# Layer-0 attention output turned by DMA transpose in fp16 halves instead of on TensorE, with a retuned slot schedule

A Trainium2 kernel in raw Bass, reviewed for correctness before it was run.

## The reference

~~~python
import numpy as np
import jax
import jax.numpy as jnp
def _softmax(x, axis=-1):
    return jax.nn.softmax(x, axis=axis)
def _gelu(x):
    return jax.nn.gelu(x, approximate=True)
def _silu(x):
    return jax.nn.silu(x)
def _sigmoid(x):
    return jax.nn.sigmoid(x)
def _layernorm(x, axis=-1, eps=1e-05):
    m = jnp.mean(x, axis=axis, keepdims=True)
    v = jnp.var(x, axis=axis, keepdims=True)
    return (x - m) / jnp.sqrt(v + eps)
def _scatter_add(tgt, idx, src, axis=0):
    return tgt.at[idx].add(src)
def _segment_sum(src, seg, n):
    return jax.ops.segment_sum(src, seg, n)
kernel_name = 'mk_adj_preln_d2_adj_r2_5cc257'
def setup_inputs(seed: int=0):
    np.random.seed(seed)
    _w = jnp.asarray
    def _rec_inputs():
        import jax
        import jax.numpy as jnp
        _gk = jax.random.key(seed)
        x = -0.0001538 + 1 * jax.random.normal(jax.random.fold_in(_gk, 1), (128, 128, 384), jnp.float32)
        _a = jax.random.bernoulli(jax.random.fold_in(_gk, 2), 0.125, (128, 128, 128))
        _a = jnp.logical_or(_a, jnp.swapaxes(_a, -1, -2))
        _a = jnp.logical_or(_a, jnp.eye(128, dtype=bool))
        _af = _a.astype(jnp.float32)
        _af = _af * jax.random.uniform(jax.random.fold_in(_gk, 3), (128, 128, 128), jnp.float32, 0.05, 0.999992)
        adj = _af
        return (x, adj)
    x, adj = _rec_inputs()
    def _L0_gnn_setup():
        import jax, jax.numpy as jnp
        import numpy as np
        B, N, D, H = (8, 512, 384, 12)
        HD = D // H
        def _split_heads(x):
            b, n, _ = x.shape
            return x.reshape(b, n, H, HD).transpose(0, 2, 1, 3)
        key = jax.random.key(seed)
        ks = jax.random.split(key, 10)
        input_graph = jax.random.normal(ks[0], (B, N, D), dtype=jnp.float32)
        u = jax.random.uniform(ks[1], (B, N, N), dtype=jnp.float32)
        keep = jax.random.uniform(ks[2], (B, N, N)) < 0.15
        adj = jnp.where(keep, u, 0.0)
        s = 1.0 / np.sqrt(D)
        Wq = jax.random.normal(ks[3], (D, D), dtype=jnp.float32) * s
        bq = jnp.zeros((D,), dtype=jnp.float32)
        Wk = jax.random.normal(ks[4], (D, D), dtype=jnp.float32) * s
        bk = jnp.zeros((D,), dtype=jnp.float32)
        Wv = jax.random.normal(ks[5], (D, D), dtype=jnp.float32) * s
        bv = jnp.zeros((D,), dtype=jnp.float32)
        beta = jnp.asarray(0.1, dtype=jnp.float32)
        return {'input_graph': input_graph, 'adj': adj, 'Wq': Wq, 'bq': bq, 'Wk': Wk, 'bk': bk, 'Wv': Wv, 'bv': bv, 'beta': beta}
    _L0_gnn_all = _L0_gnn_setup()
    _L0_gnn_in = {k: v for k, v in _L0_gnn_all.items() if k in ('Wq', 'bq', 'Wk', 'bk', 'Wv', 'bv', 'beta')}
    del _L0_gnn_all
    def _L1_gnn_setup():
        import jax, jax.numpy as jnp
        import numpy as np
        NUM_HEADS = 12
        HIDDEN = 384
        HEAD = HIDDEN // NUM_HEADS
        SCALE = HIDDEN ** (-0.5)
        key = jax.random.key(seed)
        ks = jax.random.split(key, 8)
        B, N = (16, 256)
        std = HIDDEN ** (-0.5)
        return {'x': jax.random.normal(ks[0], (B, N, HIDDEN), dtype=jnp.float32), 'encoding_bias': jax.random.normal(ks[1], (B, N, N), dtype=jnp.float32), 'Wq': jax.random.normal(ks[2], (HIDDEN, HIDDEN), dtype=jnp.float32) * std, 'Wk': jax.random.normal(ks[3], (HIDDEN, HIDDEN), dtype=jnp.float32) * std, 'Wv': jax.random.normal(ks[4], (HIDDEN, HIDDEN), dtype=jnp.float32) * std, 'bv': jax.random.normal(ks[5], (HIDDEN,), dtype=jnp.float32) * 0.01, 'Wo': jax.random.normal(ks[6], (HIDDEN, HIDDEN), dtype=jnp.float32) * std, 'bo': jax.random.normal(ks[7], (HIDDEN,), dtype=jnp.float32) * 0.01}
    _L1_gnn_all = _L1_gnn_setup()
    _L1_gnn_in = {k: v for k, v in _L1_gnn_all.items() if k in ('Wq', 'Wk', 'Wv', 'bv', 'Wo', 'bo')}
    del _L1_gnn_all
    return {'x': x, 'adj': adj, 'L0_gnn_Wq': _L0_gnn_in['Wq'], 'L0_gnn_bq': _L0_gnn_in['bq'], 'L0_gnn_Wk': _L0_gnn_in['Wk'], 'L0_gnn_bk': _L0_gnn_in['bk'], 'L0_gnn_Wv': _L0_gnn_in['Wv'], 'L0_gnn_bv': _L0_gnn_in['bv'], 'L0_gnn_beta': _L0_gnn_in['beta'], 'L1_gnn_Wq': _L1_gnn_in['Wq'], 'L1_gnn_Wk': _L1_gnn_in['Wk'], 'L1_gnn_Wv': _L1_gnn_in['Wv'], 'L1_gnn_bv': _L1_gnn_in['bv'], 'L1_gnn_Wo': _L1_gnn_in['Wo'], 'L1_gnn_bo': _L1_gnn_in['bo']}
def reference(x, adj, L0_gnn_Wq, L0_gnn_bq, L0_gnn_Wk, L0_gnn_bk, L0_gnn_Wv, L0_gnn_bv, L0_gnn_beta, L1_gnn_Wq, L1_gnn_Wk, L1_gnn_Wv, L1_gnn_bv, L1_gnn_Wo, L1_gnn_bo):
    import jax
    import jax.numpy as jnp
    def _L0_gnn_ref(input_graph, adj, Wq, bq, Wk, bk, Wv, bv, beta):
        import jax, jax.numpy as jnp
        import numpy as np
        B, N, D, H = (8, 512, 384, 12)
        HD = D // H
        def _split_heads(x):
            b, n, _ = x.shape
            return x.reshape(b, n, H, HD).transpose(0, 2, 1, 3)
        q = _split_heads(input_graph @ Wq + bq)
        k = _split_heads(input_graph @ Wk + bk)
        v = _split_heads(input_graph @ Wv + bv)
        scores = jnp.einsum('bhqd,bhkd->bhqk', q, k) / jnp.sqrt(jnp.asarray(HD, input_graph.dtype))
        adj_e = adj[:, None, :, :]
        scores = scores + beta * adj_e
        scores = jnp.where(adj_e > 0, scores, jnp.asarray(-9000000000000000.0, scores.dtype))
        probs = jax.nn.softmax(scores, axis=-1)
        out = jnp.einsum('bhqk,bhkd->bhqd', probs, v)
        return out.transpose(0, 2, 1, 3).reshape(input_graph.shape[0], input_graph.shape[1], D)
    def _L1_gnn_ref(x, encoding_bias, Wq, Wk, Wv, bv, Wo, bo):
        import jax, jax.numpy as jnp
        import numpy as np
        NUM_HEADS = 12
        HIDDEN = 384
        HEAD = HIDDEN // NUM_HEADS
        SCALE = HIDDEN ** (-0.5)
        B, N, _ = x.shape
        q = (x @ Wq.T).reshape(B, N, NUM_HEADS, HEAD)
        k = (x @ Wk.T).reshape(B, N, NUM_HEADS, HEAD)
        v = (x @ Wv.T + bv).reshape(B, N, NUM_HEADS, HEAD)
        a = jnp.einsum('bnhd,bmhd->bhnm', q, k) * SCALE + encoding_bias[:, None, :, :]
        pad_mask = jnp.all(a == 0, axis=-1)
        a = jnp.where(pad_mask[..., None], -jnp.inf, a)
        a = jax.nn.softmax(a, axis=-1)
        a = jnp.nan_to_num(a)
        o = jnp.einsum('bhnm,bmhd->bnhd', a, v).reshape(B, N, HIDDEN)
        return o @ Wo.T + bo
    h = jnp.maximum(_layernorm(x, axis=-1), 0.0)
    x = x + _L0_gnn_ref(h, adj, L0_gnn_Wq, L0_gnn_bq, L0_gnn_Wk, L0_gnn_bk, L0_gnn_Wv, L0_gnn_bv, L0_gnn_beta)
    h = jnp.maximum(_layernorm(x, axis=-1), 0.0)
    x = x + _L1_gnn_ref(h, adj, L1_gnn_Wq, L1_gnn_Wk, L1_gnn_Wv, L1_gnn_bv, L1_gnn_Wo, L1_gnn_bo)
    return x
_drawn_inputs = setup_inputs
def setup_inputs(seed=0):
    import zlib
    import numpy as np
    out = dict(_drawn_inputs(seed))
    spreads = {'L0_gnn_bq': (0.0, 0.8), 'L0_gnn_bk': (0.0, 0.8), 'L0_gnn_bv': (0.0, 0.1)}
    factors = {'L1_gnn_Wq': 8.0, 'L1_gnn_Wk': 8.0, 'L1_gnn_bv': 5.942, 'L1_gnn_bo': 6.558}
    for name, (base, spread) in spreads.items():
        noise = np.random.default_rng([zlib.crc32(name.encode()), seed]).standard_normal(out[name].shape)
        drawn = base * np.exp(spread * noise) if base else spread * noise
        out[name] = jnp.asarray(drawn.astype(out[name].dtype))
    for name, factor in factors.items():
        out[name] = (out[name] * factor).astype(out[name].dtype)
    return out
~~~

## The kernel before

This version passed the check below.

Parts that the change does not touch are left out, as marked.

~~~python
from contextlib import ExitStack
from itertools import count
import concourse.bass as bass
from concourse import mybir
F32 = mybir.dt.float32
F16 = mybir.dt.float16
ALU = mybir.AluOpType
ACT = mybir.ActivationFunctionType
AX = mybir.AxisListType
GRAPHS, NODES, DIM, HEADS = 128, 128, 384, 12
HEAD = DIM // HEADS
P = 128
KC = DIM // P
HC = P // HEAD
GROUP = 4
GROUPS = GRAPHS // GROUP
UNITS = 2 * GROUPS
TOK = GROUP * NODES
SLOTS = GROUP * KC
QK_JOBS = 2 * KC
JOBS = QK_JOBS + GROUP
STACK_DMAS = 6
WEIGHTS = 7
W_SCALE = 256.0
QK0_SCALE = 16.0
CARRIERS = 16
EPS = 1e-5
MASKED = -9000000000000000.0
HUGE = 3.0e38
SCALE = (float(HEAD) ** -0.5, float(DIM) ** -0.5)
SCORE0 = QK0_SCALE * QK0_SCALE / SCALE[0]
PROJ = (
    ((1, 0, 1), (1, 0, 2), (3, 3, 2), (4, 0, 2), (0, 0, 4), (8, 0, 0), (7, 2, 5), (0, 0, 0),
     (7, 7, 0), (4, 1, 0), (8, 3, 2), (0, 1, 12)),
    ((0, 6, 0), (2, 6, 0), (0, 7, 1), (7, 0, 5), (0, 4, 0), (9, 1, 6), (2, 2, 0), (1, 0, 2),
     (2, 7, 4), (0, 0, 2), (4, 0, 0), (7, 0, 3)),
)
PROJ_FIRST = ((0, 0, 0),) * 4 + ((4, 4, 3),) * 6 + ((4, 4, 4),) * 2
PROJ_LAST_QK = ((0, 4, 1), (1, 4, 0), (0, 4, 1), (4, 0, 1), (0, 4, 1), (5, 0, 1), (4, 1, 1), (2, 2, 1), (4, 4, 2),
                (2, 0, 0), (0, 0, 0), (0, 0, 0))
PROJ_LAST_V = ((0, 0, 5), (0, 0, 4), (0, 0, 0)) * GROUP
HIGH_AT = ((0, 1), (0, 1), (1, 0))
LOW_AT = ((0, 2), (0, 2), (1, 2))
MATMULS = 3 * KC
NORM_SLOTS = (0, 2, 3, 5)
STATS_AT = (0, 1)
MOMENTS_AT = (1, 1)
CENTRE_AT = (1, 2)
SPLIT_AT = (2, 0)
TURN_H_AT = (3, 1)
SCORES_AT = 4
INVERSE_AT = (2, 0)
WEIGH_AT = (2, 3)
TURN_INV_AT = (2, 3)
INV_T_AT = (2, 2)
O_T_AT = (3, 0)
O_NORM_AT = (3, 2)
O_HI_AT = (4, 0)
O_LO_AT = (3, 1)
TURN_ROWS_AT = (3, 4)
O_ROWS_AT = (4, 0)
X_MID_AT = (4, 1)
OUT_AT = (5, 1)
RESULT_AT = (6, 0)
STORE_AT = (9, 0)
KEEP_SLOTS = (3, 5, 7, 9)
NORM_SLOTS_FIRST = (0, 1, 2, 3)
SHARED_UNITS = 2
LOW_ROWS_AT = (3, 0)
LOAD_SLOTS = ({}, {}, {0: 3, 3: 4, 6: 5, 9: 6}, {})
HIGH_SLOTS = ({2: 0, 3: 1, 5: 2}, {}, {3: 3, 6: 4, 9: 5}, {0: 6})
LOW_SLOTS = ({4: 0, 6: 1, 8: 2}, {}, {4: 3, 7: 4, 10: 5}, {1: 6})
class Unit:
    def __init__(self, n, layer, group, half, parity, side, last):
        self.n, self.layer, self.group, self.half, self.parity = n, layer, group, half, parity
        self.side, self.last = side, last
FIRST_UNITS = ((0, 0), (0, 1), (0, 2), (1, 0), (1, 1))
LAST_UNITS = ((0, GROUPS - 2), (0, GROUPS - 1), (1, GROUPS - 3), (1, GROUPS - 2), (1, GROUPS - 1))
def layer_and_group(n):
    if n < len(FIRST_UNITS):
        return FIRST_UNITS[n]
    if n >= UNITS - len(LAST_UNITS):
        return LAST_UNITS[n - UNITS + len(LAST_UNITS)]
    return (0, (n + 1) // 2) if n % 2 else (1, n // 2 - 1)
def unit(n):
    layer, group = layer_and_group(n)
    return Unit(n, layer, group, n // 2, n % 2, group % 2, layer_and_group(n - 1) if n > 0 else None)
def loop_unit(i, k, off):
    if off % 2:
        group = (off + 1) // 2 + k
        return Unit(i * 2 + (2 * k + off), 0, i + group, i + (k + (off - 1) // 2), 1, (FIRST_LOOP + group) % 2,
                    (1, i + (group - 2)))
    group = off // 2 - 1 + k
    return Unit(i * 2 + (2 * k + off), 1, i + group, i + (k + off // 2), 0, (FIRST_LOOP + group) % 2,
                (0, i + (group + 1)))
class Phase:
    def __init__(self, attend=None, project=None, norm=None, tail=None, look=None, bias=None, keep=None,
                 weights=None, table=None, begin=0, norm_slots=NORM_SLOTS):
        self.attend, self.project, self.norm, self.tail = attend, project, norm, tail
        self.look, self.bias, self.keep, self.weights = look, bias, keep, weights
        self.table, self.begin, self.norm_slots = table, begin, norm_slots
    def counts(self):
        return self.table or PROJ[self.attend.layer]
    def part(self, s, r):
        if self.project is None:
            return []
        first = self.begin + sum(sum(c) for c in self.counts()[:s]) + sum(self.counts()[s][:r])
        return [divmod(m, MATMULS) for m in range(first, first + self.counts()[s][r])]
    def jobs_due(self, at, s, place):
        return [j for t in (s - 1, s) if 0 <= t < SLOTS for r in range(3) if at[r] == (s - t, place)
                for j, m in self.part(t, r) if m == MATMULS - 1]
FIRST_LOOP, LAST_LOOP, TURN = 3, GROUPS - 6, 12
def kept(g):
    return g, g % 2
def before():
    u = unit
    return [
        Phase(norm=u(0), weights=0, norm_slots=NORM_SLOTS_FIRST),
        Phase(project=u(0), norm=u(1), look=u(0), bias=0, weights=1, table=PROJ_FIRST, norm_slots=NORM_SLOTS_FIRST),
        Phase(attend=u(0), project=u(1), norm=u(2), look=u(1), bias=1, weights=2),
        Phase(tail=u(0), attend=u(1), project=u(2), norm=u(3), look=u(2), bias=2, keep=kept(0), weights=3),
        Phase(tail=u(1), attend=u(2), project=u(3), norm=u(4), look=u(3), bias=3, keep=kept(1)),
        Phase(tail=u(2), attend=u(3), project=u(4), norm=u(5), look=u(4)),
# ... lines 124 to 155 left out
def run_phases(eng, phase, first=0):
# ... lines 157 to 162 left out
    for p in after():
        phase(p)
def some(value):
    return not isinstance(value, int) or value > 0
def unit_of_chunk(p, s):
# ... lines 168 to 171 left out
    return p.attend, s
def finished(p, s, place, at):
    u, c = unit_of_chunk(p, s - at[0])
    if u is None or place != at[1] or c % KC != KC - 1:
# ... lines 176 to 187 left out
def chunk(u, c):
    return u.n * SLOTS + (c + 1)
def of_layer(u, b, layer):
    return u is not None and u.layer == layer
def build(nc, x, adj, w0q, b0q, w0k, b0k, w0v, b0v, beta, w1q, w1k, w1v, b1v, w1o, b1o, out):
    weights = (w0q, w0k, w0v, w1q, w1k, w1v, w1o)
    w_scale = (QK0_SCALE, QK0_SCALE, W_SCALE, W_SCALE, W_SCALE, W_SCALE, W_SCALE)
    with ExitStack() as ctx:
        def sb(name, shape, dt=F32):
            return ctx.enter_context(nc.sbuf_tensor(name, shape, dt))
        def sem(name):
            return ctx.enter_context(nc.semaphore(name))
# ... lines 200 to 222 left out
        rstd = sb("rstd", [P, GROUP])
        centred = [sb(f"centred{b}", [P, DIM]) for b in range(2)]
        h_rows32 = sb("h_rows32", [P, DIM])
        h_rows = [sb(f"h_rows{b}", [P, 2, DIM], F16) for b in range(2)]
        h = [sb(f"h{b}", [P, 2, KC, TOK], F16) for b in range(2)]
        part_hi = [sb(f"part_hi{t}", [P, KC, TOK], F16) for t in range(2)]
        part_lo = [sb(f"part_lo{t}", [P, KC, TOK], F16) for t in range(2)]
        stacked = [[sb(f"stack{t}{b}", [P, KC, HC, TOK], F16) for b in range(2)] for t in range(2)]
        v32 = [sb(f"v32{b}", [P, GROUP, DIM]) for b in range(2)]
        neg = [sb(f"neg{b}", [P, HC, NODES]) for b in range(2)]
        neg_max = sb("neg_max", [P, 2, HEADS])
        pair_sum = sb("pair_sum", [P, HC, NODES // 2])
        four_sum = [sb(f"four_sum{b}", [P, HEADS, NODES // 4]) for b in range(2)]
        row_sum = sb("row_sum", [P, HEADS])
        off_zero = sb("off_zero", [P, HEADS])
        live = sb("live", [P, HEADS])
        probs = [sb(f"probs{b}", [P, HC, NODES]) for b in range(2)]
        total = sb("total", [P, 2, HEADS])
        probs_t = [sb(f"probs_t{b}", [P, HEADS, NODES]) for b in range(2)]
        inv0 = sb("inv0", [P, 2, HEADS])
        inv1 = sb("inv1", [P, HEADS])
        inv_wide = sb("inv_wide", [P, HEADS, HEAD])
        inv_t = sb("inv_t", [P, KC, P])
        o_t = sb("o_t", [P, KC, P])
        o_norm = sb("o_norm", [P, KC, P])
        o_hi = sb("o_hi", [P, KC, P], F16)
        o_lo = sb("o_lo", [P, KC, P], F16)
        o_rows = sb("o_rows", [P, HEADS, HEAD])
        result_rows = sb("result_rows", [P, GROUP, DIM])
        def bank(name):
            return ctx.enter_context(nc.psum_tensor(name, [P, 512], F32))
        job_bank = [bank("job_bank0"), bank("job_bank1")]
        score_bank = [bank("score_bank0"), bank("score_bank1")]
        pt_bank = bank("pt_bank")
        o_bank = bank("o_bank")
        post_bank = bank("post_bank")
        inv_bank = bank("inv_bank")
        def centred_of(u, b):
            if b < 2 or not shared(u):
                return centred[b % 2][:, :]
            return (o_rows, inv_wide)[b % 2][:, :, :].rearrange("p h d -> p (h d)")
        def rows_of(u, b):
            if b < 2 or not shared(u):
                return h_rows[b % 2]
            return (o_t, o_norm)[b % 2][:, :, :].rearrange("p c q -> p (c q)").bitcast(F16).rearrange(
                "p (l d) -> p l d", l=2)
        def turned_before(u, b):
            if isinstance(u.n, int) and u.n < SHARED_UNITS:
                return u.n * 32
            return (u.n * 2 + b // 2) * 16
        def normed_rows(u, b):
            if u.layer == 1:
                return x_mid[:, b, :]
            return x_second[:, b, :] if isinstance(u.n, int) and u.n == 1 else x_norm[:, b, :]
        consts_in = sem("consts_in")
        weight_in = [sem(f"weight_in{m}") for m in range(WEIGHTS)]
# ... lines 279 to 309 left out
        pair_sum_done = sem("pair_sum_done")
        four_sum_done = sem("four_sum_done")
        row_sum_done = sem("row_sum_done")
        off_zero_done = sem("off_zero_done")
        live_done = sem("live_done")
        exp_done = sem("exp_done")
        probs_turned = sem("probs_turned")
        probs_t_ready = sem("probs_t_ready")
        pv_done = sem("pv_done")
        o_taken = sem("o_taken")
        inv1_done = sem("inv1_done")
        inv_wide_ready = sem("inv_wide_ready")
        inv_turned = sem("inv_turned")
        inv_t_ready = sem("inv_t_ready")
        o_turned = sem("o_turned")
        o_rows_ready = sem("o_rows_ready")
        o_norm_ready = sem("o_norm_ready")
        o_hi_ready = sem("o_hi_ready")
        o_lo_ready = sem("o_lo_ready")
        out_done = sem("out_done")
        result_ready = sem("result_ready")
        x_mid_ready = sem("x_mid_ready")
        x_mid_bo_ready = sem("x_mid_bo_ready")
        stored = [sem(f"stored{b}") for b in range(GROUP)]
        def staging(m):
            if m < 3:
                whole = stacked[m % 2][m // 2][:, :, :, :].rearrange("p c h t -> p (c h t)").bitcast(F32)
                return whole[:, 0:KC * DIM].rearrange("p (c n) -> p c n", c=KC)
            return (x_mid, x_mid_bo[0], x_mid_bo[1], result_rows)[m - 3][:, 0:KC, :]
        x_second = probs_t[1][:, :, :].rearrange("p h q -> p (h q)").rearrange("p (b d) -> p b d", b=GROUP)
# ... lines 340 to 343 left out
        def _(sp):
# ... lines 345 to 348 left out
            def load_weight(m):
                sp.dma_start(staging(m), weights[m].rearrange("(c p) n -> p c n", p=P)).then_inc(weight_in[m], 16)
            load_weight(0)
            load_first(2)
# ... lines 353 to 363 left out
            def stack(u, j):
                t, c = j % 2, j // 2
                if j == 0 and isinstance(u.n, int) and u.n == 0:
                    sp.wait_ge(w_lo_ready, 3)
                if j == 0 and some(u.n * SLOTS - SLOTS):
                    sp.wait_ge(scores_done, u.n * SLOTS - SLOTS)
                sp.wait_ge(part_hi_ready, u.n * QK_JOBS + (j + 1))
                for r in ((0, 2), (0, 1))[t]:
                    sp.dma_start(stacked[t][u.parity][HEAD * r:HEAD * (r + 1), c, :, :],
                                 part_hi[t][:, c, :]).then_inc(stack_in[c][u.parity], 16)
                r = (1, 2)[t]
                sp.wait_ge(part_lo_ready, u.n * QK_JOBS + (j + 1))
                sp.dma_start(stacked[t][u.parity][HEAD * r:HEAD * (r + 1), c, :, :],
                             part_lo[t][:, c, :]).then_inc(stack_in[c][u.parity], 16)
            def phase(p):
                for s in range(SLOTS):
                    if s == 0 and p.attend is not None and p.attend.layer == 0:
                        g = p.attend.group
                        if not isinstance(g, int) or g + 1 < GROUPS:
                            sp.wait_ge(bias_ready, g + 1)
                            sp.dma_start(adj0[:, :, :], adj_groups[g + 1]).then_inc(adj0_in, 16)
                    if s == 1 and p.look is not None and p.look.layer == 1:
                        u = p.look
                        sp.wait_ge(neg_ready, u.n * SLOTS - SLOTS)
                        sp.dma_start(adj1[u.side][:, :, :], adj_groups[u.group]).then_inc(adj1_in, 16)
                    for j in p.jobs_due(LOW_AT, s, 0):
                        if j < QK_JOBS:
                            stack(p.project, j)
                    for place in range(2):
                        u, b = finished(p, s, place, STORE_AT)
                        if of_layer(u, b, 1):
                            sp.wait_ge(result_ready, u.group * GROUP + (b + 1))
                            sp.dma_start(out[u.group * GROUP + b, :, :], result_rows[:, b, :]).then_inc(stored[b], 16)
                        u, b = normed_in(p, s, place, TURN_H_AT)
                        if u is not None:
                            sp.wait_ge(h_rows_ready, u.n * GROUP + (b + 1))
                            if b == 0 and some(u.n * JOBS - JOBS):
                                sp.wait_ge(job_done, u.n * JOBS - JOBS)
                            sp.sem_inc(h_turning, 1)
# ... lines 403 to 405 left out
                    for place in (1, 2):
                        for j in p.jobs_due(LOW_AT, s, place):
                            if j < QK_JOBS:
                                stack(p.project, j)
                    if p.tail is not None and p.tail.layer == 0 and s == (4 if p.attend.layer == 0 else 6):
                        g = p.tail.group
                        if not isinstance(g, int) or g + 1 < GROUPS:
                            sp.wait_ge(x_mid_ready, g * GROUP + GROUP)
                            sp.dma_start(x_res[:, :, :], x_groups[g + 1]).then_inc(x_res_in, 16)
                    if s == 10 and p.norm is not None and p.norm.layer == 0:
                        g = p.norm.group
                        if isinstance(g, int) and g < 2:
# ... lines 418 to 435 left out
        def _(pool):
            def carry():
                at = next(carried_p) % CARRIERS
                pool.tensor_tensor(carrier_p[:, at:at + 1], minus_half[:, :], minus_half[:, :], ALU.add)
            pool.memset(ident[:, :], 0.0).then_inc(ident_zero, 1)
            pool.memset(minus_half[:, :], -0.5).then_inc(half_ready, 1)
            pool.wait_ge(ident_zero, 1)
# ... lines 443 to 449 left out
            def split(u, b):
# ... lines 451 to 455 left out
                pool.wait_ge(centred_ready, n + 1)
                if some(n):
                    pool.wait_ge(h_rows_ready, n)
                if some(turned_before(u, b)):
                    pool.wait_ge(h_in[b % 2], turned_before(u, b))
                carry()
                pool.tensor_scalar(h_rows[b % 2][:, 0, :], centred[b % 2][:, :], rstd[:, b:b + 1], 1.0,
                                   ALU.mult, ALU.mult).then_inc(h_halves_ready, 1)
                pool.tensor_scalar(h_rows32[:, :], centred[b % 2][:, :], rstd[:, b:b + 1], 1.0,
                                   ALU.mult, ALU.mult).then_inc(h_halves_ready, 1)
                pool.wait_ge(h_halves_ready, (n - SHARED_UNITS * GROUP) * 2 + 2)
                pool.tensor_tensor(h_rows[b % 2][:, 1, :], h_rows32[:, :], h_rows[b % 2][:, 0, :],
                                   ALU.subtract).then_inc(h_rows_ready, 1)
            def sum_scores(u, c):
                n = u.group * SLOTS + (c + 1)
                b, first = c // KC, c % KC * HC
                pool.wait_ge(neg_ready, chunk(u, c))
                if some(n - 1):
                    pool.wait_ge(four_sum_done, n - 1)
                pool.tensor_tensor(pair_sum[:, :, :], neg[c % 2][:, :, 0:NODES // 2], neg[c % 2][:, :, NODES // 2:NODES],
                                   ALU.add).then_inc(pair_sum_done, 1)
                if c % KC == 0 and some(u.group * GROUP + (b - 1)):
                    pool.wait_ge(row_sum_done, u.group * GROUP + (b - 1))
                pool.wait_ge(pair_sum_done, n)
                pool.tensor_tensor(four_sum[b % 2][:, first:first + HC, :], pair_sum[:, :, 0:NODES // 4],
                                   pair_sum[:, :, NODES // 4:NODES // 2], ALU.add).then_inc(four_sum_done, 1)
            def add_rows(u, b):
                pool.wait_ge(x_res_in, u.group * 16 + 16)
                pool.wait_ge(o_rows_ready, u.group * GROUP + (b + 1))
                if isinstance(u.n, int) and u.n == 0:
                    pool.wait_ge(w_lo_ready, 4)
                if some(u.group * GROUP + (b + 1 - GROUP)):
                    pool.wait_ge(x_mid_bo_ready, u.group * GROUP + (b + 1 - GROUP))
                    pool.wait_ge(centred_ready, layer1_unit(u.group, -1) * GROUP + (b + 1))
                pool.tensor_tensor(x_mid[:, b, :], x_res[:, b, :], o_rows[:, :, :].rearrange("p h d -> p (h d)"),
                                   ALU.add).then_inc(x_mid_ready, 1)
            def add_out_bias(g, side, b):
                if b == 0 and isinstance(g, int) and g == 0:
                    pool.wait_ge(consts_in, 96)
                if isinstance(g, int) and g < 2:
                    pool.wait_ge(w_lo_ready, 5 + g)
                if some(g * GROUP + (b + 1 - 2 * GROUP)):
                    pool.wait_ge(result_ready, g * GROUP + (b + 1 - 2 * GROUP))
                pool.wait_ge(x_mid_ready, g * GROUP + (b + 1))
                pool.tensor_tensor(x_mid_bo[side][:, b, :], x_mid[:, b, :], bo_rows[:, :], ALU.add).then_inc(x_mid_bo_ready, 1)
            def phase(p):
                for s in range(SLOTS):
                    if of_layer(p.attend, s, 1):
                        sum_scores(p.attend, s)
                    for place in range(3):
                        u, b = finished(p, s, place, X_MID_AT)
                        if of_layer(u, b, 0):
                            add_rows(u, b)
                        u, b = finished(p, s, place, O_LO_AT)
                        if of_layer(u, b, 1):
                            pool.wait_ge(o_hi_ready, u.group * GROUP + (b + 1))
                            pool.tensor_tensor(o_lo[:, :, :], o_norm[:, :, :], o_hi[:, :, :],
                                               ALU.subtract).then_inc(o_lo_ready, 1)
                        u, b = normed_in(p, s, place, SPLIT_AT)
                        if u is not None:
# ... lines 516 to 520 left out
        def _(act):
# ... lines 522 to 524 left out
            def exponentials(u, c):
                n = chunk(u, c)
                act.wait_ge(neg_ready, n)
                if some(n - 2):
                    act.wait_ge(probs_turned, n - 2)
                b, first = c // KC % 2, c % KC * HC
# ... lines 531 to 561 left out
            def high_o(u, b):
                act.wait_ge(o_norm_ready, u.group * GROUP + (b + 1))
                if some(u.group * GROUP + b):
                    act.wait_ge(out_done, u.group * GROUP + b)
                act.activation(o_hi[:, :, :], o_norm[:, :, :], ACT.Copy).then_inc(o_hi_ready, 1)
            def centre(u, b):
                n = u.n * GROUP + b
# ... lines 569 to 612 left out
        def _(dve):
# ... lines 614 to 616 left out
            def low_weight(m):
                dve.wait_ge(w_hi_ready, m + 1)
                dve.scalar_tensor_tensor(w_lo[m][:, :, :], staging(m), w_scale[m], w_hi[m][:, :, :],
                                         ALU.mult, ALU.subtract).then_inc(w_lo_ready, 1)
            def biased_scores(u, c):
                n = chunk(u, c)
# ... lines 623 to 642 left out
            def build_bias(g, u):
# ... lines 644 to 646 left out
                dve.tensor_scalar(bias0[:, :, :], adj0[:, :, :], 0.0, MASKED * SCORE0, ALU.is_le,
                                  ALU.mult).then_inc(mask_ready, 1)
                dve.wait_ge(mask_ready, g + 1)
                dve.scalar_tensor_tensor(bias0[:, :, :], adj0[:, :, :], beta_cols[:, 0:1], bias0[:, :, :],
                                         ALU.mult, ALU.add).then_inc(bias_ready, 1)
            def norm_stats(u, b):
                if u.layer == 1:
                    dve.wait_ge(x_mid_ready, u.group * GROUP + (b + 1))
                elif isinstance(u.group, int) and u.group == 0:
                    dve.wait_ge(x_first_in[b], 16)
# ... lines 657 to 661 left out
            def norm_moments(u, b):
# ... lines 663 to 670 left out
                dve.tensor_scalar(shift_var[:, b, 1:2], moments[:, 1:2], EPS, None,
                                  ALU.add).then_inc(shift_ready, 1)
            def low_rows(u, b):
                n = u.n * GROUP + b
# ... lines 675 to 678 left out
                dve.scalar_tensor_tensor(rows_of(u, b)[:, 1, :], centred_of(u, b), rstd[:, b:b + 1],
                                         rows_of(u, b)[:, 0, :], ALU.mult, ALU.subtract).then_inc(h_rows_ready, 1)
            def inverse_sums(u, b):
                dve.wait_ge(exp_done, chunk(u, b * KC + KC - 1))
# ... lines 683 to 687 left out
                dve.wait_ge(four_sum_done, u.group * SLOTS + (b * KC + KC))
                dve.tensor_reduce(row_sum[:, :], four_sum[b % 2][:, :, :], AX.X, ALU.add).then_inc(row_sum_done, 1)
                dve.tensor_scalar(off_zero[:, :], neg_max[:, b % 2, :], 0.0, None, ALU.not_equal).then_inc(off_zero_done, 1)
                dve.wait_ge(inv1_done, n)
                dve.wait_ge(row_sum_done, n)
                dve.wait_ge(off_zero_done, n)
                dve.scalar_tensor_tensor(live[:, :], row_sum[:, :], 0.0, off_zero[:, :], ALU.not_equal,
                                         ALU.max).then_inc(live_done, 1)
                if some(n - 1):
                    dve.wait_ge(inv_turned, n - 1)
                dve.wait_ge(live_done, n)
                dve.tensor_tensor(inv_wide[:, :, :], live[:, :].unsqueeze(2).to_broadcast([P, HEADS, HEAD]),
                                  inv1[:, :].unsqueeze(2).to_broadcast([P, HEADS, HEAD]),
                                  ALU.mult).then_inc(inv_wide_ready, 1)
            def low_part(u, j):
                t, c = j % 2, j // 2
                dve.wait_ge(part_hi_ready, u.n * QK_JOBS + (j + 1))
                if u.layer == 0:
                    last = dve.scalar_tensor_tensor(part_lo[t][:, c, :], job_bank[j % 2][:, :],
                                                    b_cols[t][:, c:c + 1], part_hi[t][:, c, :],
                                                    ALU.add, ALU.subtract)
                else:
                    scale = (SCALE[1] if t == 0 else 1.0) / W_SCALE
                    last = dve.scalar_tensor_tensor(part_lo[t][:, c, :], job_bank[j % 2][:, :], scale,
                                                    part_hi[t][:, c, :], ALU.mult, ALU.subtract)
                last.then_inc(part_lo_ready, 1)
            def take_v(u, b):
                dve.wait_ge(job_done, u.n * JOBS + (QK_JOBS + b + 1))
                if some(u.n * GROUP - GROUP):
                    dve.wait_ge(pv_done, u.n * GROUP - GROUP)
                dve.scalar_tensor_tensor(v32[u.parity][:, b, :], job_bank[b % 2][:, 0:DIM], 1.0 / W_SCALE,
                                         bv_rows[u.layer][:, :], ALU.mult, ALU.add).then_inc(v_ready, 1)
            def take_o(u, b):
                dve.wait_ge(pv_done, u.n * GROUP + (b + 1))
                if some(u.group * GROUP + b):
                    dve.wait_ge(o_turned, u.group * GROUP + b)
                dve.tensor_copy(o_t[:, :, :].rearrange("p c q -> p (c q)"), o_bank[:, 0:DIM]).then_inc(o_taken, 1)
            def norm_o(u, b):
                dve.wait_ge(pv_done, u.n * GROUP + (b + 1))
                dve.wait_ge(inv_t_ready, u.group * GROUP + (b + 1))
                if some(u.group * GROUP + b):
                    dve.wait_ge(o_lo_ready, u.group * GROUP + b)
                dve.tensor_tensor(o_norm[:, :, :].rearrange("p c q -> p (c q)"), o_bank[:, 0:DIM],
                                  inv_t[:, :, :].rearrange("p c q -> p (c q)"), ALU.mult).then_inc(o_norm_ready, 1)
            def make_result(u, b):
                dve.wait_ge(out_done, u.group * GROUP + (b + 1))
                dve.wait_ge(x_mid_bo_ready, u.group * GROUP + (b + 1))
                if some(u.group * 16):
                    dve.wait_ge(stored[b], u.group * 16)
                dve.scalar_tensor_tensor(result_rows[:, b, :], post_bank[:, 0:DIM], 1.0 / W_SCALE, x_mid_bo[u.side][:, b, :],
                                         ALU.mult, ALU.add).then_inc(result_ready, 1)
            def make_rows(u, b):
                dve.wait_ge(o_turned, u.group * GROUP + (b + 1))
                if some(u.group * GROUP + b):
                    dve.wait_ge(x_mid_ready, u.group * GROUP + b)
                dve.tensor_tensor(o_rows[:, :, :], post_bank[:, 0:DIM].rearrange("p (h d) -> p h d", h=HEADS),
                                  inv0[:, b % 2, :].unsqueeze(2).to_broadcast([P, HEADS, HEAD]),
                                  ALU.mult).then_inc(o_rows_ready, 1)
            def phase(p):
                bias_slot = SLOTS - 1 if p.attend is not None else 7
                for s in range(SLOTS + 1):
                    for place in range(3):
                        if s == SLOTS:
                            for j in p.jobs_due(LOW_AT, s, place):
                                take_v(p.project, j - QK_JOBS)
                            continue
                        u, c = unit_of_chunk(p, s + 1)
                        if place == 1 and u is not None:
                            biased_scores(u, c)
                        u, b = finished(p, s, place, O_T_AT)
                        if of_layer(u, b, 0):
                            take_o(u, b)
                        u, b = finished(p, s, place, O_NORM_AT)
                        if of_layer(u, b, 1):
                            norm_o(u, b)
                        for j in p.jobs_due(LOW_AT, s, place):
                            if j < QK_JOBS:
                                low_part(p.project, j)
                            else:
                                take_v(p.project, j - QK_JOBS)
                        if p.bias is not None and s == bias_slot and place == 0:
# ... lines 769 to 791 left out
            for t in range(2):
                dve.tensor_scalar(b_cols[t][:, :], b_raw[t][:, :], QK0_SCALE, None, ALU.mult).then_inc(cols_ready, 1)
            dve.tensor_scalar(beta_cols[:, :], beta_raw[:, :], SCORE0, None, ALU.mult).then_inc(cols_ready, 1)
            dve.wait_ge(cols_ready, 3)
            run_phases(dve, phase, 1)
        @block.tensor
        def _(pe):
            pe.wait_ge(ident_ready, 1)
            def project(u, j, m):
                c, n = m // 3, m % 3
                if m == 0 and isinstance(u.n, int) and u.n == 0:
                    pe.wait_ge(w_lo_ready, 3 if j >= QK_JOBS else j % 2 + 1)
                if j == 0 and m == 0:
                    pe.wait_ge(h_in[0], u.n * 32 + 32)
# ... lines 806 to 842 left out
            def turn_probs(u, c):
                n = chunk(u, c)
                pe.wait_ge(exp_done, n)
                if some(n - 1):
                    pe.wait_ge(probs_t_ready, n - 1)
                for h in range(HC):
                    last = pe.transpose(pt_bank[:, P * h:P * (h + 1)], probs[c % 2][:, h, :], ident[:, :])
                last.then_inc(probs_turned, 1)
            def weigh_values(u, b):
                pe.wait_ge(probs_t_ready, chunk(u, b * KC + KC - 1))
                pe.wait_ge(v_ready, u.n * GROUP + (b + 1))
                if b > 0:
                    pe.wait_ge(o_norm_ready if u.layer == 1 else o_taken, u.group * GROUP + b)
                elif u.last is not None:
                    pe.wait_ge(o_norm_ready if u.last[0] == 1 else o_taken, u.last[1] * GROUP + GROUP)
                for h in range(HEADS):
                    d, f = HEAD * (h % HC), P * (h // HC)
                    last = pe.matmul(o_bank[d:d + HEAD, f:f + P], v32[u.parity][:, b, HEAD * h:HEAD * (h + 1)],
                                     probs_t[b % 2][:, h, :], start=True, stop=True)
                last.then_inc(pv_done, 1)
            def free_post_bank(u, b):
                if b > 0:
                    pe.wait_ge(result_ready if u.layer == 1 else o_rows_ready, u.group * GROUP + b)
                elif u.last is not None:
                    pe.wait_ge(result_ready if u.last[0] == 1 else o_rows_ready, u.last[1] * GROUP + GROUP)
            def turn_rows(u, b):
                pe.wait_ge(o_taken, u.group * GROUP + (b + 1))
                free_post_bank(u, b)
                for c in range(KC):
                    last = pe.transpose(post_bank[:, P * c:P * (c + 1)], o_t[:, c, :], ident[:, :])
                last.then_inc(o_turned, 1)
            def turn_inverse(u, b):
                pe.wait_ge(inv_wide_ready, u.group * GROUP + (b + 1))
                if some(u.group * GROUP + b):
                    pe.wait_ge(inv_t_ready, u.group * GROUP + b)
                for c in range(KC):
                    last = pe.transpose(inv_bank[:, P * c:P * (c + 1)],
                                        inv_wide[:, HC * c:HC * (c + 1), :].rearrange("p h d -> p (h d)"),
                                        ident[:, :])
                last.then_inc(inv_turned, 1)
            def project_out(u, b):
                n = u.group * GROUP + (b + 1)
                free_post_bank(u, b)
                pe.wait_ge(o_hi_ready, n)
                for c in range(KC):
                    pe.matmul(post_bank[:, 0:DIM], o_hi[:, c, :], w_hi[6][:, c, :], start=(c == 0), stop=False)
                    pe.matmul(post_bank[:, 0:DIM], o_hi[:, c, :], w_lo[6][:, c, :], start=False, stop=False)
                pe.wait_ge(o_lo_ready, n)
                for c in range(KC):
                    last = pe.matmul(post_bank[:, 0:DIM], o_lo[:, c, :], w_hi[6][:, c, :], start=False,
                                     stop=(c == KC - 1))
                last.then_inc(out_done, 1)
            def phase(p):
                for s in range(SLOTS):
                    for place in range(5):
                        u, c = unit_of_chunk(p, s + 2)
                        if place == SCORES_AT and u is not None:
                            scores(u, c)
                        u, b = finished(p, s, place, TURN_ROWS_AT)
                        if of_layer(u, b, 0):
                            turn_rows(u, b)
                        u, b = finished(p, s, place, WEIGH_AT)
                        if u is not None:
                            weigh_values(u, b)
                        u, b = finished(p, s, place, TURN_INV_AT)
                        if of_layer(u, b, 1):
                            turn_inverse(u, b)
                        u, b = finished(p, s, place, OUT_AT)
                        if of_layer(u, b, 1):
                            project_out(u, b)
                        if place in (0, 2, 3):
# ... lines 914 to 922 left out
NAMES = ("x", "adj", "L0_gnn_Wq", "L0_gnn_bq", "L0_gnn_Wk", "L0_gnn_bk", "L0_gnn_Wv", "L0_gnn_bv", "L0_gnn_beta",
         "L1_gnn_Wq", "L1_gnn_Wk", "L1_gnn_Wv", "L1_gnn_bv", "L1_gnn_Wo", "L1_gnn_bo")
TURNED = ("L1_gnn_Wq", "L1_gnn_Wk", "L1_gnn_Wv", "L1_gnn_Wo")
HEADS_INNERMOST = ("L0_gnn_Wq", "L0_gnn_bq", "L0_gnn_Wk", "L0_gnn_bk", "L1_gnn_Wq", "L1_gnn_Wk")
def kernel(**inputs):
# ... lines 928 to 932 left out
    for name in NAMES:
# ... lines 934 to 940 left out
        args.append(nc.dram_tensor(f"in_{name}", a.shape, mybir.dt.from_np(a.dtype), kind="ExternalInput").ap())
    args.append(nc.dram_tensor("out_x", (GRAPHS, NODES, DIM), F32, kind="ExternalOutput").ap())
# ... lines 943 to 946 left out
~~~

## The change

The layer-0 attention output, which lands transposed in `o_bank`, is no longer turned back by TensorE through `post_bank`. VectorE splits it into an fp16 high half and an fp16 remainder, one DMA transpose on the sync queue turns both, GpSimd adds the halves into `o_rows`, and VectorE scales the rows in place by the inverse softmax sums. This takes transposes off TensorE and leaves `post_bank` to the layer-1 output projection. The projection tables and the slot and place constants are retuned around the new chain.

~~~diff
--- before.py
+++ after.py
@@ -29,41 +29,42 @@
 HUGE = 3.0e38
 SCALE = (float(HEAD) ** -0.5, float(DIM) ** -0.5)
 SCORE0 = QK0_SCALE * QK0_SCALE / SCALE[0]
 PROJ = (
-    ((1, 0, 1), (1, 0, 2), (3, 3, 2), (4, 0, 2), (0, 0, 4), (8, 0, 0), (7, 2, 5), (0, 0, 0),
-     (7, 7, 0), (4, 1, 0), (8, 3, 2), (0, 1, 12)),
-    ((0, 6, 0), (2, 6, 0), (0, 7, 1), (7, 0, 5), (0, 4, 0), (9, 1, 6), (2, 2, 0), (1, 0, 2),
-     (2, 7, 4), (0, 0, 2), (4, 0, 0), (7, 0, 3)),
+    ((4, 0, 0), (0, 0, 1), (1, 6, 3), (2, 0, 1), (1, 0, 4), (4, 1, 1), (5, 5, 3), (2, 3, 5),
+     (2, 5, 0), (4, 0, 0), (8, 2, 4), (0, 2, 11)),
+    ((1, 2, 2), (0, 9, 0), (0, 7, 0), (10, 0, 1), (1, 3, 3), (9, 2, 5), (0, 2, 2), (1, 3, 0),
+     (1, 7, 5), (1, 0, 2), (6, 0, 0), (3, 0, 2)),
 )
 PROJ_FIRST = ((0, 0, 0),) * 4 + ((4, 4, 3),) * 6 + ((4, 4, 4),) * 2
 PROJ_LAST_QK = ((0, 4, 1), (1, 4, 0), (0, 4, 1), (4, 0, 1), (0, 4, 1), (5, 0, 1), (4, 1, 1), (2, 2, 1), (4, 4, 2),
                 (2, 0, 0), (0, 0, 0), (0, 0, 0))
 PROJ_LAST_V = ((0, 0, 5), (0, 0, 4), (0, 0, 0)) * GROUP
-HIGH_AT = ((0, 1), (0, 1), (1, 0))
-LOW_AT = ((0, 2), (0, 2), (1, 2))
+HIGH_AT = ((0, 1), (0, 1), (0, 3))
+LOW_AT = ((0, 2), (0, 2), (1, 1))
 MATMULS = 3 * KC
-NORM_SLOTS = (0, 2, 3, 5)
+NORM_SLOTS = (0, 2, 4, 6)
 STATS_AT = (0, 1)
 MOMENTS_AT = (1, 1)
-CENTRE_AT = (1, 2)
+CENTRE_AT = (2, 0)
 SPLIT_AT = (2, 0)
-TURN_H_AT = (3, 1)
+TURN_H_AT = (3, 0)
 SCORES_AT = 4
 INVERSE_AT = (2, 0)
 WEIGH_AT = (2, 3)
 TURN_INV_AT = (2, 3)
 INV_T_AT = (2, 2)
 O_T_AT = (3, 0)
 O_NORM_AT = (3, 2)
-O_HI_AT = (4, 0)
+O_HI_AT = (3, 3)
 O_LO_AT = (3, 1)
-TURN_ROWS_AT = (3, 4)
-O_ROWS_AT = (4, 0)
-X_MID_AT = (4, 1)
+TURN_O_AT = (3, 1)
+ADD_HALVES_AT = (5, 0)
+O_ROWS_AT = (5, 1)
+X_MID_AT = (6, 0)
 OUT_AT = (5, 1)
-RESULT_AT = (6, 0)
-STORE_AT = (9, 0)
+RESULT_AT = (6, 2)
+STORE_AT = (7, 0)
 KEEP_SLOTS = (3, 5, 7, 9)
 NORM_SLOTS_FIRST = (0, 1, 2, 3)
 SHARED_UNITS = 2
 LOW_ROWS_AT = (3, 0)
@@ -94,12 +95,12 @@
     return Unit(i * 2 + (2 * k + off), 1, i + group, i + (k + off // 2), 0, (FIRST_LOOP + group) % 2,
                 (0, i + (group + 1)))
 class Phase:
     def __init__(self, attend=None, project=None, norm=None, tail=None, look=None, bias=None, keep=None,
-                 weights=None, table=None, begin=0, norm_slots=NORM_SLOTS):
+                 weights=None, table=None, begin=0, norm_slots=None):
         self.attend, self.project, self.norm, self.tail = attend, project, norm, tail
         self.look, self.bias, self.keep, self.weights = look, bias, keep, weights
-        self.table, self.begin, self.norm_slots = table, begin, norm_slots
+        self.table, self.begin, self.norm_slots = table, begin, norm_slots or NORM_SLOTS
     def counts(self):
         return self.table or PROJ[self.attend.layer]
     def part(self, s, r):
         if self.project is None:
@@ -242,9 +243,10 @@
         inv0 = sb("inv0", [P, 2, HEADS])
         inv1 = sb("inv1", [P, HEADS])
         inv_wide = sb("inv_wide", [P, HEADS, HEAD])
         inv_t = sb("inv_t", [P, KC, P])
-        o_t = sb("o_t", [P, KC, P])
+        o_halves = sb("o_halves", [P, 2, KC, P], F16)
+        o_turned = sb("o_turned", [P, 2, KC, P], F16)
         o_norm = sb("o_norm", [P, KC, P])
         o_hi = sb("o_hi", [P, KC, P], F16)
         o_lo = sb("o_lo", [P, KC, P], F16)
         o_rows = sb("o_rows", [P, HEADS, HEAD])
@@ -263,10 +265,11 @@
             return (o_rows, inv_wide)[b % 2][:, :, :].rearrange("p h d -> p (h d)")
         def rows_of(u, b):
             if b < 2 or not shared(u):
                 return h_rows[b % 2]
-            return (o_t, o_norm)[b % 2][:, :, :].rearrange("p c q -> p (c q)").bitcast(F16).rearrange(
-                "p (l d) -> p l d", l=2)
+            if b == 2:
+                return o_halves[:, :, :, :].rearrange("p l c q -> p l (c q)")
+            return o_turned[:, :, :, :].rearrange("p l c q -> p l (c q)")
         def turned_before(u, b):
             if isinstance(u.n, int) and u.n < SHARED_UNITS:
                 return u.n * 32
             return (u.n * 2 + b // 2) * 16
@@ -315,14 +318,17 @@
         exp_done = sem("exp_done")
         probs_turned = sem("probs_turned")
         probs_t_ready = sem("probs_t_ready")
         pv_done = sem("pv_done")
+        o_high_taken = sem("o_high_taken")
         o_taken = sem("o_taken")
         inv1_done = sem("inv1_done")
         inv_wide_ready = sem("inv_wide_ready")
         inv_turned = sem("inv_turned")
         inv_t_ready = sem("inv_t_ready")
-        o_turned = sem("o_turned")
+        o_turning = sem("o_turning")
+        o_turned_in = sem("o_turned_in")
+        o_added = sem("o_added")
         o_rows_ready = sem("o_rows_ready")
         o_norm_ready = sem("o_norm_ready")
         o_hi_ready = sem("o_hi_ready")
         o_lo_ready = sem("o_lo_ready")
@@ -374,8 +380,17 @@
                 r = (1, 2)[t]
                 sp.wait_ge(part_lo_ready, u.n * QK_JOBS + (j + 1))
                 sp.dma_start(stacked[t][u.parity][HEAD * r:HEAD * (r + 1), c, :, :],
                              part_lo[t][:, c, :]).then_inc(stack_in[c][u.parity], 16)
+            def turn_o(u, b):
+                n = u.group * GROUP + (b + 1)
+                if some(n - 1):
+                    sp.wait_ge(o_added, n - 1)
+                sp.sem_inc(o_turning, 1)
+                sp.wait_ge(o_taken, n)
+                sp.sem_inc(o_turning, 1)
+                sp.dma_start_transpose(o_turned[:, :, :, :].rearrange("p l c q -> p (l c) q"),
+                                       o_halves[:, :, :, :].rearrange("p l c q -> p (l c q)")).then_inc(o_turned_in, 16)
             def phase(p):
                 for s in range(SLOTS):
                     if s == 0 and p.attend is not None and p.attend.layer == 0:
                         g = p.attend.group
@@ -389,8 +404,11 @@
                     for j in p.jobs_due(LOW_AT, s, 0):
                         if j < QK_JOBS:
                             stack(p.project, j)
                     for place in range(2):
+                        u, b = finished(p, s, place, TURN_O_AT)
+                        if of_layer(u, b, 0):
+                            turn_o(u, b)
                         u, b = finished(p, s, place, STORE_AT)
                         if of_layer(u, b, 1):
                             sp.wait_ge(result_ready, u.group * GROUP + (b + 1))
                             sp.dma_start(out[u.group * GROUP + b, :, :], result_rows[:, b, :]).then_inc(stored[b], 16)
@@ -478,8 +496,16 @@
                     pool.wait_ge(row_sum_done, u.group * GROUP + (b - 1))
                 pool.wait_ge(pair_sum_done, n)
                 pool.tensor_tensor(four_sum[b % 2][:, first:first + HC, :], pair_sum[:, :, 0:NODES // 4],
                                    pair_sum[:, :, NODES // 4:NODES // 2], ALU.add).then_inc(four_sum_done, 1)
+            def add_halves(u, b):
+                n = u.group * GROUP + (b + 1)
+                pool.wait_ge(o_turned_in, n * 16)
+                if some(n - 1):
+                    pool.wait_ge(x_mid_ready, n - 1)
+                pool.tensor_tensor(o_rows[:, :, :].rearrange("p h d -> p (h d)"),
+                                   o_turned[:, 0, :, :].rearrange("p c q -> p (c q)"),
+                                   o_turned[:, 1, :, :].rearrange("p c q -> p (c q)"), ALU.add).then_inc(o_added, 1)
             def add_rows(u, b):
                 pool.wait_ge(x_res_in, u.group * 16 + 16)
                 pool.wait_ge(o_rows_ready, u.group * GROUP + (b + 1))
                 if isinstance(u.n, int) and u.n == 0:
@@ -502,8 +528,11 @@
                 for s in range(SLOTS):
                     if of_layer(p.attend, s, 1):
                         sum_scores(p.attend, s)
                     for place in range(3):
+                        u, b = finished(p, s, place, ADD_HALVES_AT)
+                        if of_layer(u, b, 0):
+                            add_halves(u, b)
                         u, b = finished(p, s, place, X_MID_AT)
                         if of_layer(u, b, 0):
                             add_rows(u, b)
                         u, b = finished(p, s, place, O_LO_AT)
@@ -717,12 +746,18 @@
                     dve.wait_ge(pv_done, u.n * GROUP - GROUP)
                 dve.scalar_tensor_tensor(v32[u.parity][:, b, :], job_bank[b % 2][:, 0:DIM], 1.0 / W_SCALE,
                                          bv_rows[u.layer][:, :], ALU.mult, ALU.add).then_inc(v_ready, 1)
             def take_o(u, b):
+                n = u.group * GROUP + (b + 1)
                 dve.wait_ge(pv_done, u.n * GROUP + (b + 1))
-                if some(u.group * GROUP + b):
-                    dve.wait_ge(o_turned, u.group * GROUP + b)
-                dve.tensor_copy(o_t[:, :, :].rearrange("p c q -> p (c q)"), o_bank[:, 0:DIM]).then_inc(o_taken, 1)
+                if some(n - 1):
+                    dve.wait_ge(o_turned_in, (n - 1) * 16)
+                values = o_bank[:, 0:DIM]
+                high = o_halves[:, 0, :, :].rearrange("p c q -> p (c q)")
+                dve.tensor_copy(high, values).then_inc(o_high_taken, 1)
+                dve.wait_ge(o_high_taken, n)
+                dve.scalar_tensor_tensor(o_halves[:, 1, :, :].rearrange("p c q -> p (c q)"), values, 1.0, high,
+                                         ALU.mult, ALU.subtract).then_inc(o_taken, 1)
             def norm_o(u, b):
                 dve.wait_ge(pv_done, u.n * GROUP + (b + 1))
                 dve.wait_ge(inv_t_ready, u.group * GROUP + (b + 1))
                 if some(u.group * GROUP + b):
@@ -736,12 +771,10 @@
                     dve.wait_ge(stored[b], u.group * 16)
                 dve.scalar_tensor_tensor(result_rows[:, b, :], post_bank[:, 0:DIM], 1.0 / W_SCALE, x_mid_bo[u.side][:, b, :],
                                          ALU.mult, ALU.add).then_inc(result_ready, 1)
             def make_rows(u, b):
-                dve.wait_ge(o_turned, u.group * GROUP + (b + 1))
-                if some(u.group * GROUP + b):
-                    dve.wait_ge(x_mid_ready, u.group * GROUP + b)
-                dve.tensor_tensor(o_rows[:, :, :], post_bank[:, 0:DIM].rearrange("p (h d) -> p h d", h=HEADS),
+                dve.wait_ge(o_added, u.group * GROUP + (b + 1))
+                dve.tensor_tensor(o_rows[:, :, :], o_rows[:, :, :],
                                   inv0[:, b % 2, :].unsqueeze(2).to_broadcast([P, HEADS, HEAD]),
                                   ALU.mult).then_inc(o_rows_ready, 1)
             def phase(p):
                 bias_slot = SLOTS - 1 if p.attend is not None else 7
@@ -859,19 +892,8 @@
                     d, f = HEAD * (h % HC), P * (h // HC)
                     last = pe.matmul(o_bank[d:d + HEAD, f:f + P], v32[u.parity][:, b, HEAD * h:HEAD * (h + 1)],
                                      probs_t[b % 2][:, h, :], start=True, stop=True)
                 last.then_inc(pv_done, 1)
-            def free_post_bank(u, b):
-                if b > 0:
-                    pe.wait_ge(result_ready if u.layer == 1 else o_rows_ready, u.group * GROUP + b)
-                elif u.last is not None:
-                    pe.wait_ge(result_ready if u.last[0] == 1 else o_rows_ready, u.last[1] * GROUP + GROUP)
-            def turn_rows(u, b):
-                pe.wait_ge(o_taken, u.group * GROUP + (b + 1))
-                free_post_bank(u, b)
-                for c in range(KC):
-                    last = pe.transpose(post_bank[:, P * c:P * (c + 1)], o_t[:, c, :], ident[:, :])
-                last.then_inc(o_turned, 1)
             def turn_inverse(u, b):
                 pe.wait_ge(inv_wide_ready, u.group * GROUP + (b + 1))
                 if some(u.group * GROUP + b):
                     pe.wait_ge(inv_t_ready, u.group * GROUP + b)
@@ -881,9 +903,10 @@
                                         ident[:, :])
                 last.then_inc(inv_turned, 1)
             def project_out(u, b):
                 n = u.group * GROUP + (b + 1)
-                free_post_bank(u, b)
+                if some(n - 1):
+                    pe.wait_ge(result_ready, n - 1)
                 pe.wait_ge(o_hi_ready, n)
                 for c in range(KC):
                     pe.matmul(post_bank[:, 0:DIM], o_hi[:, c, :], w_hi[6][:, c, :], start=(c == 0), stop=False)
                     pe.matmul(post_bank[:, 0:DIM], o_hi[:, c, :], w_lo[6][:, c, :], start=False, stop=False)
@@ -897,11 +920,8 @@
                     for place in range(5):
                         u, c = unit_of_chunk(p, s + 2)
                         if place == SCORES_AT and u is not None:
                             scores(u, c)
-                        u, b = finished(p, s, place, TURN_ROWS_AT)
-                        if of_layer(u, b, 0):
-                            turn_rows(u, b)
                         u, b = finished(p, s, place, WEIGH_AT)
                         if u is not None:
                             weigh_values(u, b)
                         u, b = finished(p, s, place, TURN_INV_AT)
~~~

## The check

The check is the build for the chip, then a run in the instruction-level simulator with its race detector on. The run must end, and the outputs must be finite and agree with the reference within bounds. The ways it can end:

A. it passes
B. a data race: two accesses to the same memory (SBUF, PSUM or DRAM) that nothing orders, a PSUM bank conflict among them
C. a semaphore race: a wait that different increments can meet, or an increment or clear that is not ordered with a wait and can change what the wait sees
D. deadlock or hang: instructions wait on each other for ever, whether the build finds the cycle, the simulator stops, or the run times out
E. NaN or inf turns up in an output or on the way
F. wrong values: finite, but they differ from the reference by more than the check allows
G. a read of memory that was never written or still holds another tile's data, or an access out of bounds
H. the build refuses the kernel: no space, an operand or instruction that the hardware rules do not allow, or a check of the builder such as low-precision accumulation
I. the chip stops the program with an error

## The review, before the run

**`o_halves`.** VectorE writes it in `take_o`, and the SP transpose reads it. The second write waits for the first through `o_high_taken`. SP waits for `o_taken` at `n`. The next `take_o` waits for `o_turned_in` at `(n - 1) * 16`, so the transpose has finished reading.

**`o_turned`.** The DMA writes it and Pool reads it after `pool.wait_ge(o_turned_in, n * 16)`. SP holds transpose n until `o_added` reaches n-1. Only one transpose is in flight on `o_turned_in`, so no partial counts from two DMAs can mix. Over 128 graphs the semaphore ends at 2048 and `o_turning` at 256.

**`o_rows`.** The order is `add_halves`, then `make_rows` in place after `o_added`, then `add_rows` after `o_rows_ready`. The next `add_halves` waits for `x_mid_ready` at n-1. This is closed.

**Startup sharing.** Units 0 and 1 borrow `o_halves` and `o_turned` as `rows_of` for b = 2 and 3, and `o_rows` as centred storage. The first `take_o` has no reuse wait because n-1 is 0.
- It stands at slot 5 of the phase that projects unit 1.
- With the new `PROJ[0]`, job 0 of unit 1 ends at slot 2, r=1, and its `low_part` runs at slot 2, place 2.
- That goes back through ACT and PE to `h_in`, so VectorE already knows unit 1's rows were turned. The `h_in[1]` wait is off the page, but a job over all 512 tokens needs it.
- `o_taken` carries the order to SP, and `o_turned_in` carries it to Pool's first write of `o_rows`.

**`inv0`.** `make_rows(b)` moved to slot 3b+7, place 1. `inverse_sums(b+2)` overwrites `inv0[:, b % 2, :]` at slot 3b+10, place 0. Formerly `make_rows(b+1)` at slot 3b+9 gave an explicit order; it now comes after the overwrite. `take_o(b+1)` at slot 3b+8 waits on VectorE's own `o_high_taken`, which is issued after `make_rows(b)`, so the older read is complete. The read of a fresh `inv0` is ordered through `o_taken`, DMA and `o_added`.

**PSUM.** Both reads of `o_bank` precede `o_taken`, which `weigh_values` awaits. In the shown code `post_bank` has only `project_out` and `make_result`, so `result_ready` at n-1 suffices.

**Queue order.** SP at (3b+5, 1) waits for VectorE at (3b+5, 0) and Pool at (3b+4, 0). With a layer-0 attend, the `x_res` load at the end of slot 4 waits for `x_mid` b=3 at Pool slot 5, place 0. That needs only the transpose from SP slot 2, so there is no cycle. Layer-1 `norm_stats` at slots 0, 2, 4, 6 meet `x_mid` at slots 8 and 11 of the phase before and 2 and 5 of this one.

**Project tables.** Both sum to 90, which is ten jobs of nine. Job j+2 starts after `low_part(j)` in both tables. The tightest case is layer 1, job 6 at slot 5, r=2, after the low part of job 4 at (5, 2).

**Layout.** `o_turned[q, l, c, p]` with p = 32·(h%4)+d and c = h//4 flattens to h·32+d, matching `o_rows`. The transpose is 2-byte, SBUF to SBUF, in the `[P, 6, 128]` shape that fits the existing `h` layout. Both kinds of transpose issue from SP; the Trainium skill's page "DMA: Bandwidth & Descriptors" warns of corruption only between different transposing streams.

**Numerics.** The unnormalised output is at most about 128 times |v|, far under the fp16 range. The two halves keep about 22 bits.

**Space.** The change adds 1536 bytes per partition. Estimating the hidden tensors gives about 212,200 of roughly 212,990 usable bytes, which is tight but fits.

**Least trust.** `HIGH_AT` and `O_HI_AT` now use place 3 on ACT, whose loop is not shown. If that loop covered only three places, `part_hi_ready` would stall. `CENTRE_AT` and `SPLIT_AT` also now coincide at (2, 0). The tables look machine-tuned, and the `norm_slots or NORM_SLOTS` edit fits a tuner that rebuilds and runs the kernel, so a stall would have shown.

Chances: A 76, B 9, C 2, D 6, E 1, F 2, G 1, H 3, I 0.

Forecast: A.

## The result

The version passed the check. It also gave the right result on a Trainium2 chip.

## Why

The version holds because each new buffer's hand-overs carry a semaphore, and the moved slots keep every waiter behind the work it needs. The code explains the order; the passing check and the right result on the chip confirm the whole, not each line.

**Both halves and `o_bank`.** `take_o` reads `o_bank` twice, once for the high half and once for the remainder. The second operation waits with `dve.wait_ge(o_high_taken, n)`, and only it raises `o_taken`. SP starts the transpose after `sp.wait_ge(o_taken, n)`, and `weigh_values` waits on `o_taken` before it fills `o_bank` again. Had `o_taken` sat on the first copy, the transpose could have read an unwritten remainder, and TensorE could have written `o_bank` under VectorE's second read (not run).

**Reuse of `o_halves` and `o_turned`.** The direct waits are `dve.wait_ge(o_turned_in, (n - 1) * 16)` and `sp.wait_ge(o_added, n - 1)`. The schedule gives a second cover. On VectorE, `make_rows(b)` at slot 3b+7 waits for `o_added`, and `take_o(b+1)` follows it at slot 3b+8. Dropping either direct wait alone would therefore probably leave the order intact (not run).

**`o_rows`.** Pool writes it, VectorE scales it in place, and Pool reads it. Those steps are chained by `o_added` and `o_rows_ready`. The next Pool write waits with `pool.wait_ge(x_mid_ready, n - 1)`. Within a group that wait is the direct order against the previous `add_rows`, because the transpose for n does not depend on it there.

**`inv0`.** This is the least visible order. `make_rows(b)` reads `inv0[:, b % 2, :]` at slot 3b+7, and `inverse_sums(b+2)` comes at slot 3b+10. Between them `take_o(b+1)` waits on VectorE's own `o_high_taken`, issued after the read. Moving `O_ROWS_AT` one slot later would put the read behind that wait, and another order would be needed (not run).

**Progress.** On VectorE, layer-1 `norm_stats` for b = 3 stands at slot 6, place 1. The `make_rows` it depends on stands earlier, at slot 4, place 1, and Pool's `add_rows` is at slot 5. Had the statistics been placed ahead of that `make_rows`, VectorE would have waited for `x_mid_ready`, which needs its own later `o_rows_ready`: a deadlock (not run). On SP, `turn_o` for b = 3 falls at slot 2 of the tail, before the `x_res` load that waits for the same graph's `x_mid_ready`.

**Counts.** Both new `PROJ` tables sum to 90, which is ten jobs of nine matmuls. The last value job now falls due at slot 12, place 1, which VectorE's loop over `SLOTS + 1` still reaches.

**Startup.** Units 0 and 1 borrow `o_halves` and `o_turned` for rows. VectorE reaches the first `take_o` at slot 5, after unit 1's first `low_part` at slot 2, place 2. For `o_halves`, the line `pe.wait_ge(h_in[0], u.n * 32 + 32)` closes it. For `o_turned` the matching `h_in[1]` wait is not printed.

**Values.** The head and column layout after the transpose flattens to h·32+d, which is the order of `o_rows`. Two fp16 halves keep about 22 bits; one half would keep about 11, and whether the check would accept that is not shown.

ACT's loop is not printed, but a run that ends means that it serves place 3, since `part_hi_ready` and `o_hi_ready` would otherwise fall short. The evidence does not settle how near the memory limit the build came or how large the numerical margin is. The new `o_turning` is only incremented and never waited on, so it cannot block.

## On a chip

The Trainium skill's page "DMA: Bandwidth & Descriptors" reports silent corruption when two different descriptor streams transpose at once. The new transpose is issued from SP, and the version did give the right result on a Trainium2 chip; a single right result does not measure rare timing.

## The review in hindsight

The forecast was right. The deciding step was following each buffer round its full cycle and then placing every waiter at its slot. The `inv0` paragraph mattered most: it saw that the old explicit order had gone and found the replacement in `take_o`'s own wait on `o_high_taken`.

There is one real flaw. The doubt over place 3 on ACT was eased with "The tables look machine-tuned" and the guess that a stall "would have shown". That is a guess about how the constants were made, not a line of code, and it could not have closed the doubt. The review did leave that place as the one of least trust, which was fair.

It also did not notice that two of the reuse waits are covered a second time by `make_rows` standing before the next `take_o`. That would have strengthened the case against a race.

## What to carry to other kernels

When a step moves from one engine to a DMA, follow each buffer round the whole cycle: write, read, and next write. When a value is taken in two operations, check that the semaphore that frees the source and starts the reader sits on the last one. When slots move, look also at old buffers such as `inv0`, whose order may have rested on a neighbour's wait. Then place each waiter and the work it needs in each engine's code order.
